# A change to a kernel

A Trainium2 kernel in raw Bass. Each change is traced through the code before it is run; then its result is given, and at the end why.

## The inputs

From the reference program:

~~~python
kernel_name = 'mk_seq_postln_d1_jaxref_r8_6d6125'
~~~

The reference program's inputs, by name, type and shape:

~~~text
L0_attn_x: float32 [16, 512, 128]
L0_attn_w_qkv: float32 [384, 128]
L0_attn_w_proj: float32 [128, 128]
L0_attn_q_norm_w: float32 [8]
L0_attn_k_norm_w: float32 [8]
L0_ffn_w_q: float32 [2048, 128]
L0_ffn_keys: float32 [8, 32, 2, 128]
L0_ffn_expert_down: float32 [1024, 128]
L0_ffn_expert_up: float32 [1024, 128]
L0_ffn_norm_w: float32 [128]
~~~

## The kernel

This version passes the check below. Parts that the changes do not touch are left out, as marked.

~~~python
import concourse.bass as bass
from concourse import mybir
from contextlib import ExitStack
from itertools import islice
class Signal:
    def __init__(self, sem, per_batch, seed=0):
        self.sem, self.per_batch, self.seed = sem, per_batch, seed
    def value(self, b, n):
        assert self.seed + n >= 1 or (isinstance(b, int) and b * self.per_batch + self.seed + n >= 1)
        return b * self.per_batch + (self.seed + n)
def attention_then_peer_layer(nc, x, w_qkv, w_proj, q_norm_w, k_norm_w, w_q, keys, expert_down, expert_up,
                              norm_w, rope_table, out):
    fp32, bf16, fp16, u16, i32 = (
        mybir.dt.float32, mybir.dt.bfloat16, mybir.dt.float16, mybir.dt.uint16, mybir.dt.int32)
    ALU, ACT, AX = mybir.AluOpType, mybir.ActivationFunctionType, mybir.AxisListType
    P = 128
    BATCH, T, D = x.shape
    NT = T // P
# ... lines 19 to 22 left out
    H, NK, TOPK = keys.shape[0], keys.shape[1], 8
    NEXP = expert_down.shape[0]
    NHI = NEXP // P
    NCAND = 20
# ... lines 27 to 34 left out
    with ctx:
        def sb(name, shape, dt):
            return ctx.enter_context(nc.sbuf_tensor(name, shape, dt))
# ... lines 38 to 41 left out
        ident = sb("ident", [P, P], fp32)
        ident_b = sb("ident_b", [P, P], bf16)
        causal = sb("causal", [P, P], bf16)
        cand_no = sb("cand_no", [P, NCAND, TOPK], u16)
        wqkvT = sb("wqkvT", [P, 3 * D], fp32)
        wprojT = sb("wprojT", [P, D], fp32)
        simW = sb("simW", [P, 2, H, NK], fp32)
# ... lines 49 to 73 left out
        r1 = xr
        stats = sb("stats", [P, NT, 6], fp32)
        mv = [sb("mv1", [P, NT, 2], fp32), sb("mv2", [P, NT, 2], fp32)]
        var = sb("var", [P, 2, NT], fp32)
        rs = sb("rs", [P, 2, NT], fp32)
        rs_t = sb("rs_t", [P, 2, NT], fp32)
        y_new = sb("y_new", [P, NT, D], fp32)
        y = sb("y", [P, NT, D], fp32)
        yi = sb("yi", [P, NT, D], fp32)
        oT = oTn = yi[:, :, :].rearrange("p t d -> p (t d)")
        sims = sb("sims", [P, 2, 2, H, NK], fp32)
        topv = sb("topv", [P, NT, 2, H, TOPK], fp32)
        topi = sb("topi", [P, NT, 2, H, TOPK], u16)
        i12 = sb("i12", [P, 2, H, TOPK], fp16)
        candv = sb("candv", [P, 2, H, NCAND], fp32)
# ... lines 89 to 99 stand in the diff
        hi_no = sb("hi_no", [P, 2 * NHI], u16)
        onehot = sb("onehot", [P, 2, P, P], bf16)
        hot_hi = sb("hot_hi", [P, P // 2, 2 * NHI], bf16)
        hi_flat = hot_hi[:, :, :].rearrange("p t c -> p (t c)")
        eint = hi_flat.bitcast(u16)[:, 0:512].rearrange("p (a t c) -> p a t c", a=2, c=2)
        wrest = hi_flat.bitcast(fp32)[:, 256:512].rearrange("p (a t) -> p a t", a=2)
        whot = sb("whot", [P, P, 3, 2 * NHI], bf16)
        hid = sb("hid", [P, NHI, T], fp32)
        tmp = onehot[:, :, :, :].rearrange("p a t c -> p (a t c)").bitcast(fp32)
        wq_raw = tmp[:, 0:2048].rearrange("p (g d) -> p g d", g=16)
        keys_raw = tmp[:, 2048:2560].rearrange("p (c s d) -> p c s d", c=2, s=2)
        keysT = tmp[:, 2560:3072]
        wqkv_raw = tmp[:, 3072:3456].rearrange("p (g d) -> p g d", g=3)
        wproj_raw = tmp[:, 3456:3584]
        down_raw = tmp[:, 3584:4608].rearrange("p (g d) -> p g d", g=8)
# ... lines 115 to 123 left out
        S = [pb("S0"), pb("S1")]
# ... lines 125 to 127 left out
        G = [pb("G0"), pb("G1")]
        def stacked(bank):
            return bank[:, :].bitcast(bf16).rearrange("p (j t) -> p j t", j=NPAIR)
# ... lines 131 to 134 left out
        def signal(name, per_batch, seed=0):
            return Signal(sem(name), per_batch, seed)
# ... lines 137 to 156 left out
        exp_done = signal("exp_done", NG * UNITS, 2)
        pv_done = signal("pv_done", NG, 1)
        oT_done = signal("oT_done", NG, 1)
        rden_done = signal("rden_done", NG)
        o_done = signal("o_done", NG)
        oTn_done = signal("oTn_done", 1)
        ln1 = signal("ln1", 5 + ROOT_STEPS, 5 + ROOT_STEPS)
        yi_done = signal("yi_done", 1)
        f_ready = signal("f_ready", 14)
        xn_done = signal("xn_done", 1)
        sims_done = signal("sims_done", NT, 1)
        topv_done = signal("topv_done", NT)
        top1_done = signal("top1_done", NT, 2)
        i12_done = signal("i12_done", NT)
        cand_done = signal("cand_done", NT, 1)
# ... lines 172 to 179 stand in the diff
        hot_done = signal("hot_done", 4)
        g_ready = signal("g_ready", 8)
        g_free = signal("g_free", 8, 2)
        ffn_ready = signal("ffn_ready", 1)
        ln2 = signal("ln2", 4, 3 * 4)
        root_alone = signal("root_alone", ROOT_STEPS)
        kept = signal("kept", 1, 1)
        out_ready = signal("out_ready", 1)
        seeded = [out_stored, sims_done, hid_done, kept, rot_done, stack_done, exp_done, pv_done, oT_done, ln1, dec, ln2, cand_done, top1_done, g_free]
        peak_ready = signal("peak_ready", NT * NH)
        peak_done = signal("peak_done", NT * NH)
        shift_steps = signal("shift_steps", 1 + 4 * NT)
        shift_turned = signal("shift_turned", NT)
        shift_added = signal("shift_added", NT)
        bound_steps = sem("bound_steps")
# ... lines 195 to 202 left out
        F_USES += [("sel", [(dec, 2)])]
# ... lines 204 to 206 left out
        def number(uses, use):
            return [name for name, _ in uses].index(use)
# ... lines 209 to 216 left out
            return S[number(C_USES, use) % 2]
        def c_filled(b, use):
            return c_ready.value(b, number(C_USES, use) + 1)
        def wait_c_empty(eng, b, use):
            i = number(C_USES, use) - 2
            if i < 0:
                eng.wait_ge(exp_done.sem, exp_done.value(b, 0))
            else:
                wait_read(eng, b, C_USES, i)
        def bank_f(use):
            return F[number(F_USES, use) % 2]
        def f_filled(b, use):
            return f_ready.value(b, number(F_USES, use) + 1)
        def wait_f_empty(eng, b, use):
            wait_read(eng, b, F_USES, number(F_USES, use) - 2)
# ... lines 232 to 239 stand in the diff
            loads = [
                (wq_raw, w_q.rearrange("(g p) d -> p g d", p=P)),
                (keys_raw, keys.rearrange("(c h) k s d -> (h k) c s d", c=2)),
                (wqkv_raw, w_qkv.rearrange("(g p) d -> p g d", p=P)),
                (wproj_raw, w_proj),
                (down_raw, expert_down.rearrange("(g p) d -> p g d", p=P)),
                (up[:, :, :], expert_up.rearrange("(g p) d -> p g d", p=P)),
                (normw[:, :], norm_w.rearrange("(p a) -> p a", a=1)),
                (qkw[:, 0, :], q_norm_w.rearrange("(a n) -> a n", a=1).to_broadcast([P, HD])),
                (qkw[:, 1, :], k_norm_w.rearrange("(a n) -> a n", a=1).to_broadcast([P, HD])),
                (rope[:, :, :, :], rope_table.rearrange("(t p) c d -> p t c d", p=P)),
            ]
            for dst, src in loads:
                sp.dma_start(dst, src).then_inc(w_loaded, 16)
            def load_xa(b):
# ... lines 255 to 282 left out
        def _(pool):
            pool.memset(ident[:, :], 0.0).then_inc(zero_done, 1)
            pool.memset(ident_b[:, :], 0.0).then_inc(zero_done, 1)
            pool.memset(causal[:, :], 0.0).then_inc(zero_done, 1)
            pool.wait_ge(zero_done, 3)
            for m in (ident, ident_b):
# ... lines 289 to 292 left out
            pool.iota(cand_no[:, :, :], pattern=[[1, NCAND], [0, TOPK]], base=0, channel_multiplier=0).then_inc(const_done, 1)
            pool.iota(lo_no[:, :], pattern=[[1, P]], base=0, channel_multiplier=0).then_inc(const_done, 1)
            for i in range(2):
                rows, own, other = slice(64 * i, 64 * i + 64), slice(NHI * i, NHI * i + NHI), slice(NHI - NHI * i, 2 * NHI - NHI * i)
                pool.wait_ge(const_done, 5 + 2 * i)
                pool.iota(hi_no[rows, own], pattern=[[P, NHI]], base=0, channel_multiplier=0).then_inc(const_done, 1)
                pool.wait_ge(const_done, 6 + 2 * i)
                pool.iota(hi_no[rows, other], pattern=[[0, NHI]], base=NEXP, channel_multiplier=0).then_inc(const_done, 1)
            pool.wait_ge(const_done, 9)
            def rotate(b, half):
                pool.wait_ge(qn_done.sem, qn_done.value(b, half + 1))
                pool.wait_ge(stack_done.sem, stack_done.value(b, half))
                for i in range(2):
                    for dst, tab in ((qk_a, cosw), (qk_u, sinw)):
                        w = tab[:, 2 * half + i].unsqueeze(2).to_broadcast([P, 2, NH, HD])
                        pool.tensor_tensor(dst[:, :, i], qk_n[:, :, i], w, ALU.mult).then_inc(rope_done.sem, 1)
                pool.wait_ge(rope_done.sem, rope_done.value(b, 4 * half + 4))
                a, u, r = (x[:, :, :, :, :].rearrange("p s t h d -> p (s t h) d") for x in (qk_a, qk_u, qk_r))
                pool.tensor_tensor(r[:, :, 0:4], a[:, :, 0:4], u[:, :, 4:8], ALU.subtract).then_inc(rot_done.sem, 1)
                pool.tensor_tensor(r[:, :, 4:8], a[:, :, 4:8], u[:, :, 0:4], ALU.add).then_inc(rot_done.sem, 1)
            def split(b, half):
                st = stack[:, :, :, :, :, :].rearrange("p s t h c d -> p (s t h) c d")
                u, r = (x[:, :, :, :, :].rearrange("p s t h d -> p (s t h) d") for x in (qk_u, qk_r))
                pool.wait_ge(first_done.sem, first_done.value(b, half + 1))
                pool.tensor_tensor(u, r, st[:, :, 2, :], ALU.subtract).then_inc(rest_done.sem, 1)
                pool.wait_ge(second_done.sem, second_done.value(b, half + 1))
                pool.tensor_tensor(st[:, 0:32, 4, :], u[:, 0:32], st[:, 0:32, 5, :], ALU.subtract)
                pool.tensor_tensor(st[:, 32:64, 0, :], u[:, 32:64], st[:, 32:64, 5, :], ALU.subtract)\
# ... lines 321 to 326 stand in the diff
                    last = pool.tensor_scalar(i12[:, side], topi[:, t, side], float(scale), None, ALU.mult)
                last.then_inc(i12_done.sem, 1)
                pool.wait_ge(i12_done.sem, i12_done.value(b, t + 1))
                last = None
                for dst, one, two in ((candv, topv[:, t, 0], topv[:, t, 1]), (cande, i12[:, 0], i12[:, 1])):
                    c = dst[:, t % 2]
                    pool.tensor_tensor(c[:, :, 0:8], one[:, :, 0:1].to_broadcast([P, H, 8]), two, ALU.add)
                    pool.tensor_tensor(c[:, :, 8:12], one[:, :, 1:2].to_broadcast([P, H, 4]), two[:, :, 0:4],
                                       ALU.add)
                    pool.tensor_tensor(c[:, :, 12:16].rearrange("p h (a b) -> p h a b", a=2),
                                       one[:, :, 2:4].unsqueeze(3).to_broadcast([P, H, 2, 2]),
                                       two[:, :, 0:2].unsqueeze(2).to_broadcast([P, H, 2, 2]), ALU.add)
                    last = pool.tensor_tensor(c[:, :, 16:20], one[:, :, 4:8],
                                              two[:, :, 0:1].to_broadcast([P, H, 4]), ALU.add)
                last.then_inc(cand_done.sem, 1)
# ... lines 342 to 351 stand in the diff
                pool.wait_ge(ln2.sem, ln2.value(b, 1 - ln2.per_batch))
                pass_wait(pool)
                pool.tensor_copy(y[:, :, :], y_new[:, :, :]).then_inc(kept.sem, 1)
            def iteration(b, late, older, nxt):
                if late is not None:
                    candidates(late, 0)
                    candidates(late, 1)
                    gather(late, 0)
                    candidates(late, 2)
                    gather(late, 1)
                    candidates(late, 3)
                    gather(late, 2)
                    gather(late, 3)
                if nxt is not None:
                    for half in range(2):
# ... lines 367 to 379 left out
        def _(act):
            act.wait_ge(w_loaded, 160)
            spare_in = normw[0:1, 0:1]
            def normed(b):
                act.wait_ge(f_ready.sem, f_filled(b, "xn"))
                bank = bank_f("xn")
                act.activation(xn[:, :], bank[:, :], ACT.Copy, scale=normw[:, 0:1]).then_inc(xn_done.sem, 1)
            def similarities(b, t):
                act.wait_ge(f_ready.sem, f_filled(b, f"sims{t}"))
                act.wait_ge(top1_done.sem, top1_done.value(b, t - 1))
                bank = bank_f(f"sims{t}")
                act.activation(sims[:, t % 2].rearrange("p s h k -> p (s h k)"), bank[:, :], ACT.Copy)\
                    .then_inc(sims_done.sem, 1)
            def hidden(b, c):
                act.wait_ge(f_ready.sem, f_filled(b, f"hid{c}"))
                bank = bank_f(f"hid{c}")
                act.activation(hid[:, c, :], bank[:, :], ACT.Gelu).then_inc(hid_done.sem, 1)
            def taken_qkv(b, t):
                act.wait_ge(c_ready.sem, c_filled(b, f"qkv{t}"))
                bank = bank_c(f"qkv{t}")
                act.wait_ge(rot_done.sem, rot_done.value(b, t // 2 * 2))
                sides = bank[:, 0:2 * D].rearrange("p (s h d) -> p s h d", s=2, h=NH)
                act.activation(qk_a[:, :, t % 2], sides, ACT.Square)
                act.activation(qk_n[:, :, t % 2], sides, ACT.Copy).then_inc(sq_done.sem, 1)
                act.activation(vp[:, t, :, 0:HD], bank[:, 2 * D:3 * D].rearrange("p (h d) -> p h d", h=NH), ACT.Copy)\
                    .then_inc(v_done.sem, 1)
            def first_parts(b, half):
                st = stack[:, :, :, :, :, :].rearrange("p s t h c d -> p (s t h) c d")
                r = qk_r[:, :, :, :, :].rearrange("p s t h d -> p (s t h) d").unsqueeze(2)\
                    .to_broadcast([P, 64, 3, HD])
# ... lines 410 to 412 left out
            def second_parts(b, half):
                st = stack[:, :, :, :, :, :].rearrange("p s t h c d -> p (s t h) c d")
                u = qk_u[:, :, :, :, :].rearrange("p s t h d -> p (s t h) d").unsqueeze(2)\
                    .to_broadcast([P, 64, 2, HD])
# ... lines 417 to 446 left out
            def iteration(b, late, older, nxt):
# ... lines 448 to 507 left out
        def _(pe):
# ... lines 509 to 512 left out
            for bank, quad in zip((S[0], S[1], OV, A), range(4)):
                for i in range(4):
                    last = nc.tensor.transpose(bank[:, i * P:(i + 1) * P], raw[4 * quad + i], ident[:, :])
                last.then_inc(set_tr, 1)
            pe.wait_ge(set_ev, 4)
            for s in range(2):
                for h in range(H):
                    col = (s * H + h) * NK
# ... lines 521 to 526 left out
            def transpose_x(b):
                pe.wait_ge(xa_loaded.sem, xa_loaded.value(b, 16))
                wait_c_empty(pe, b, "xT")
                for t in range(NT):
                    last = nc.tensor.transpose(bank_c("xT")[:, t * P:(t + 1) * P], xa[:, t, :], ident[:, :])
# ... lines 532 to 538 left out
            def transpose_stack(b, t):
                pe.wait_ge(stack_done.sem, stack_done.value(b, t // 2 + 1))
                for side, use in enumerate("QK"):
                    wait_c_empty(pe, b, f"{use}{t}")
                    st = stack[:, side, t % 2].rearrange("p (j h) s d -> p j (h s d)", h=2)
                    for j in range(NPAIR):
                        last = nc.tensor.transpose(stacked(bank_c(f"{use}{t}"))[:, j, :], st[:, j, :], ident_b[:, :])
                    last.then_inc(c_ready.sem, 1)
            def shift_by_maxima(b):
                pe.wait_ge(kT_done.sem, kT_done.value(b, NT))
                wait_a_empty(pe, b, "o0")
                for t in range(NT):
                    keys_up_to = (t + 1) * P
                    for h in range(NH):
# ... lines 553 to 555 left out
                        nc.tensor.matmul(A[:, 0:keys_up_to], qT[:, h // 2, t * P:keys_up_to],
                                         kT[h % 2][:, h // 2, 0:keys_up_to], start=True, stop=False,
                                         skip_group_check=True)
                        nc.tensor.matmul(A[:, t * P:keys_up_to], causal[:, :], ident_b[:, :], start=False,
                                         stop=True, skip_group_check=True).then_inc(peak_ready.sem, 1)
                pe.wait_ge(peak_done.sem, peak_done.value(b, NT * NH))
                for t in range(NT):
# ... lines 563 to 566 left out
                    for j in range(NPAIR):
                        last = nc.tensor.transpose(stacked(A)[:, j, :], st[:, j, :], ident_b[:, :])
                    last.then_inc(shift_turned.sem, 1)
                pe.wait_ge(shift_added.sem, shift_added.value(b, NT))
            def scores(b, g, units):
                if g == 0:
                    pe.wait_ge(kT_done.sem, kT_done.value(b, NT))
                for u in units:
# ... lines 575 to 577 left out
                    bank = S[n % 2]
                    for half, kc, col in SCORES[u % 5]:
                        pe_k = kT[half][:, j, kc * P:(kc + 1) * P]
                        nc.tensor.matmul(bank[:, col:col + T - kc * P], pe_k, qT[:, j, kc * P:T],
                                         start=True, stop=False, skip_group_check=True)
                        last = nc.tensor.matmul(bank[:, col:col + P], ident_b[:, :], causal[:, :],
                                                start=False, stop=True, skip_group_check=True)
                    last.then_inc(s_ready.sem, 1)
            def attend(b, g):
# ... lines 587 to 590 left out
                for kc in range(NT):
                    for i in range(4):
                        last = nc.tensor.matmul(
                            OV[32 * i:32 * i + HD + 1, kc * P:T], vp[:, kc, 4 * g + i, :],
                            prob[:, i, KC_AT[kc]:KC_AT[kc] + T - kc * P], start=(kc == 0), stop=(kc == NT - 1),
                            skip_group_check=True)
                last.then_inc(pv_done.sem, 1)
            def transpose_o(b, g):
                pe.wait_ge(oT_done.sem, oT_done.value(b, g + 1))
                wait_a_empty(pe, b, f"o{g}")
                for t in range(NT):
                    last = nc.tensor.transpose(A[:, t * P:(t + 1) * P], oT[:, t * P:(t + 1) * P], ident[:, :])
                last.then_inc(a_ready.sem, 1)
            def turn_outputs(b):
                pe.wait_ge(o_done.sem, o_done.value(b, NG))
                wait_a_empty(pe, b, "oTn")
                for t in range(NT):
                    last = nc.tensor.transpose(A[:, t * P:(t + 1) * P],
                                               o[:, t].rearrange("p h d -> p (h d)"), ident[:, :])
# ... lines 610 to 617 left out
            def project_similarities(b, t):
                bank = bank_f(f"sims{t}")
                wait_f_empty(pe, b, f"sims{t}")
                pe.wait_ge(xn_done.sem, xn_done.value(b, 1))
                nc.tensor.matmul(bank[:, :], xn[:, t * P:(t + 1) * P],
                                 simW[:, :, :, :].rearrange("p s h k -> p (s h k)"), start=True, stop=True)\
                    .then_inc(f_ready.sem, 1)
            def transpose_yi(b):
                bank = bank_f("xn")
                pe.wait_ge(yi_done.sem, yi_done.value(b, 1))
                wait_f_empty(pe, b, "xn")
                for t in range(NT):
                    last = nc.tensor.transpose(bank[:, t * P:(t + 1) * P], yi[:, t, :], ident[:, :])
                last.then_inc(f_ready.sem, 1)
            def hidden_products(b):
                for c in range(NHI):
                    bank = bank_f(f"hid{c}")
# ... lines 635 to 648 stand in the diff
            def weights(b, part):
                chunk, quarter = part // 4, part % 4
                pair, bank = chunk // 4, G[chunk % 2]
                if part % 8 == 0:
                    pe.wait_ge(hot_done.sem, hot_done.value(b, part // 8 + 1))
                if quarter == 0:
                    pe.wait_ge(g_free.sem, g_free.value(b, chunk - 1))
                for i in range(8 * quarter, 8 * quarter + 8):
                    t = chunk % 4 * 32 + i
                    for w_part in range(3):
                        last = nc.tensor.matmul(bank[:, 16 * i:16 * i + 16], onehot[:, pair, t, :],
                                                whot[:, t, w_part, :],
                                                start=(w_part == 0), stop=(w_part == 2))
                if quarter == 3:
                    last.then_inc(g_ready.sem, 1)
            def expert_outputs(b):
                pe.wait_ge(g_free.sem, g_free.value(b, 8))
                batches = min(3, BATCH - b) if isinstance(b, int) else 3
                pe.wait_ge(oT_done.sem, oT_done.value(b, NG * batches))
                for t in range(NT):
                    for c in range(NHI):
                        last = nc.tensor.matmul(OV[:, t * P:(t + 1) * P], hid[:, c, t * P:(t + 1) * P],
                                                up[:, c, :], start=(c == 0), stop=(c == NHI - 1))
                last.then_inc(ffn_ready.sem, 1)
            def iteration(b, late, older, nxt, shifted):
                for step in range(NG * UNITS):
                    g, u = step // UNITS, step % UNITS
                    if b is not None:
                        scores(b, g, [u])
# ... lines 678 to 688 stand in the diff
                    attend(b, NG - 1)
                if nxt is not None:
                    transpose_x(nxt)
                if b is not None:
                    transpose_o(b, NG - 1)
                if nxt is not None:
                    project_qkv(nxt, 0)
                    project_qkv(nxt, 1)
                if b is not None:
                    turn_outputs(b)
                    project_out(b)
                if nxt is not None:
                    project_qkv(nxt, 2)
                    project_qkv(nxt, 3)
                if older is not None:
                    expert_outputs(older)
                if late is not None:
                    hidden_products(late)
                if nxt is not None:
                    transpose_stack(nxt, 0)
                    transpose_stack(nxt, 1)
                if b is not None:
# ... lines 711 to 725 stand in the diff
            def layer(shifted):
                iteration(None, None, None, 0, shifted)
                iteration(0, None, None, 1, shifted)
                iteration(1, 0, None, 2, shifted)
                with nc.Fori(2, BATCH - 1, engines=bass.OrderedEngineSet([pe.engine]), hint_back_edge=True) as b:
                    iteration(b, b - 1, b - 2, b + 1, shifted)
                iteration(BATCH - 1, BATCH - 2, BATCH - 3, None, shifted)
                iteration(None, BATCH - 1, BATCH - 2, None, shifted)
                iteration(None, None, BATCH - 1, None, shifted)
            with pe.If(far_scores == 0):
                layer(False)
            with pe.If(far_scores != 0):
                layer(True)
        @block.vector
        def _(dve):
# ... lines 741 to 743 left out
            rows = stack[:, :, :, :, :, :].rearrange("p s t h c d -> p s (t h) (c d)")
            dve.memset(rows[:, 0, :, spare:], 0.0)
            dve.memset(rows[:, 1, :, spare + 3:], 0.0)
            dve.memset(rows[:, 1, :, spare:spare + 3], 1.0)
# ... lines 748 to 751 left out
            for tab, k in ((cosw, 0), (sinw, 1)):
                for s in range(2):
                    for half in range(2):
                        dve.scalar_tensor_tensor(
                            tab[:, :, s, 4 * half:4 * half + 4], rope[:, :, k, :], float(HD) ** 0.5,
                            qkw[:, s, 4 * half:4 * half + 4].unsqueeze(1).to_broadcast([P, NT, 4]),
                            ALU.mult, ALU.mult)
            dve.tensor_tensor(qkw_sq, qkw, qkw, ALU.mult).then_inc(bound_steps, 1)
# ... lines 760 to 762 left out
            dve.tensor_tensor(score_sq, pair_sq[:, 0, :], pair_sq[:, 1, :], ALU.mult).then_inc(bound_steps, 1)
            dve.wait_ge(bound_steps, 3)
            dve.tensor_reduce(most_sq, score_sq, AX.X, ALU.max).then_inc(bound_steps, 1)
# ... lines 766 to 778 left out
            def inverse_root(x, y, t, steps, b, n, beside=()):
                los = iter(beside)
                def step(instruction):
# ... lines 782 to 785 left out
                step(dve.tensor_scalar(yb, x.bitcast(i32), 1, None, ALU.logical_shift_right))
                dve.wait_ge(steps.sem, steps.value(b, n + 1))
                step(dve.tensor_scalar(yb, yb, -1.0, float(0x5F3759DF), ALU.mult, ALU.add))
                for k in range(n + 2, n + ROOT_STEPS, 3):
                    dve.wait_ge(steps.sem, steps.value(b, k))
                    step(dve.tensor_tensor(t, x, y, ALU.mult))
                    dve.wait_ge(steps.sem, steps.value(b, k + 1))
                    step(dve.scalar_tensor_tensor(t, t, -0.5, y, ALU.mult, ALU.mult))
                    dve.wait_ge(steps.sem, steps.value(b, k + 2))
                    step(dve.scalar_tensor_tensor(y, t, 1.5, y, ALU.add, ALU.mult))
                dve.wait_ge(steps.sem, steps.value(b, n + ROOT_STEPS))
            def normalise(b, half, older=None, beside=()):
# ... lines 798 to 800 left out
                dve.tensor_reduce(qk_ms[:, 0:64], groups(qk_a), AX.X, ALU.add).then_inc(ms_done.sem, 1)
                dve.wait_ge(ms_done.sem, ms_done.value(b, half + 1))
                dve.tensor_scalar(qk_ms[:, 0:64], qk_ms[:, 0:64], HD * RMS_EPS, None, ALU.add)\
# ... lines 804 to 806 left out
                if older is not None:
                    dve.wait_ge(ln2.sem, ln2.value(older, 4))
                    cols = 64 + NT
                inverse_root(qk_ms[:, 0:cols], qk_rs[:, 0:cols], qk_t[:, 0:cols], qroot, b, n + 1, beside)
                dve.tensor_tensor(groups(qk_n), groups(qk_n), qk_rs[:, 0:64].unsqueeze(2).to_broadcast([P, 64, HD]),
                                  ALU.mult).then_inc(qn_done.sem, 1)
            def shift_by_maxima(b):
                for n in range(NT * NH):
                    t, h = n // NH, n % NH
                    dve.wait_ge(peak_ready.sem, peak_ready.value(b, n + 1))
                    dve.tensor_reduce(peak[:, t, h:h + 1], A[:, 0:(t + 1) * P], AX.X, ALU.max)\
# ... lines 818 to 821 left out
                for t in range(NT):
# ... lines 823 to 826 left out
                    dve.tensor_scalar(first, peak[:, t, :], -1.0, None, ALU.mult).then_inc(shift_steps.sem, 1)
                    dve.wait_ge(shift_steps.sem, shift_steps.value(b, 2 + 4 * t))
                    dve.scalar_tensor_tensor(peak_rest[:, t, :], peak[:, t, :], -1.0, first, ALU.mult,
# ... lines 830 to 837 left out
                    dve.tensor_tensor(qt, qt, stacked(A), ALU.add).then_inc(shift_added.sem, 1)
            def normalise_o(b, g):
                if g == 0:
                    dve.wait_ge(out_stored.sem, out_stored.value(b, -32))
                dve.wait_ge(a_ready.sem, a_filled(b, f"o{g}"))
                heads = A[:, :].rearrange("p (t h c) -> p t h c", t=NT, h=4)
                dve.reciprocal(rden[:, :, :], heads[:, :, :, HD]).then_inc(rden_done.sem, 1)
                dve.wait_ge(rden_done.sem, rden_done.value(b, g + 1))
                dve.tensor_tensor(o[:, :, 4 * g:4 * g + 4, :], heads[:, :, :, 0:HD],
                                  rden[:, :, :].unsqueeze(3).to_broadcast([P, NT, 4, HD]), ALU.mult)\
                    .then_inc(o_done.sem, 1)
# ... lines 849 to 859 left out
            def norm1(b, beside=()):
                dve.wait_ge(a_ready.sem, a_filled(b, "proj"))
                dve.wait_ge(xr_loaded.sem, xr_loaded.value(b, 16))
                dve.tensor_tensor(r1[:, :, :].rearrange("p t d -> p (t d)"), A[:, :],
                                  xr[:, :, :].rearrange("p t d -> p (t d)"), ALU.add).then_inc(ln1.sem, 1)
                moments(r1, 0, ln1, b)
                dve.tensor_scalar(var[:, 0, :], mv[0][:, :, 1], LN_EPS, None, ALU.add)
                dve.tensor_scalar(var[:, 1, :], mv[0][:, :, 1], 1.0 + RMS_EPS, RMS_EPS * LN_EPS,
                                  ALU.mult, ALU.add).then_inc(ln1.sem, 1)
                dve.wait_ge(ln1.sem, ln1.value(b, 4))
                inverse_root(var[:, :, :], rs[:, :, :], rs_t[:, :, :], ln1, b, 4, beside)
                for t in range(NT):
                    last = dve.tensor_scalar(yi[:, t, :], r1[:, t, :], mv[0][:, t, 0:1], rs[:, 1, t:t + 1],
                                             ALU.subtract, ALU.mult)
                last.then_inc(yi_done.sem, 1)
            def norm1_rows(b):
                dve.wait_ge(kept.sem, kept.value(b, 0))
                for t in range(NT):
                    last = dve.tensor_scalar(y_new[:, t, :], r1[:, t, :], mv[0][:, t, 0:1], rs[:, 0, t:t + 1],
                                             ALU.subtract, ALU.mult)
                last.then_inc(ln1.sem, 1)
            def norm2(b):
# ... lines 882 to 884 left out
                dve.tensor_tensor(r2[:, :, :].rearrange("p t d -> p (t d)"), OV[:, :],
                                  y[:, :, :].rearrange("p t d -> p (t d)"), ALU.add).then_inc(ln2.sem, 1)
                moments(r2, 1, ln2, b)
                dve.tensor_scalar(qk_ms[:, 64:64 + NT], mv[1][:, :, 1], LN_EPS, None, ALU.add)\
# ... lines 889 to 893 left out
            def norm2_rows(b):
                for t in range(NT):
                    last = dve.tensor_scalar(r2[:, t, :], r2[:, t, :], mv[1][:, t, 0:1],
                                             qk_rs[:, 64 + t:65 + t], ALU.subtract, ALU.mult)
                last.then_inc(out_ready.sem, 1)
            def top_keys(b, t):
                dve.wait_ge(sims_done.sem, sims_done.value(b, t + 1))
                pass_wait(dve)
                for s in range(2):
                    for h in range(H):
# ... lines 904 to 907 left out
                for s in range(2):
                    for h in range(H):
                        last = dve.max_index(topi[:, t, s, h, :], topv[:, t, s, h, :], sims[:, t % 2, s, h, :])
                last.then_inc(top1_done.sem, 1)
            def top_pairs(b, t):
                if t == 0 and not (isinstance(b, int) and b + 1 >= BATCH):
                    dve.wait_ge(stack_done.sem, stack_done.value(b + 1, 2))
                dve.wait_ge(cand_done.sem, cand_done.value(b, t + 1))
                pass_wait(dve)
                for h in range(H):
                    last = dve.max(out=fsel[:, t, h, :], in_=candv[:, t % 2, h, :])
                last.then_inc(fsel_done.sem, 1)
                dve.wait_ge(fsel_done.sem, fsel_done.value(b, t + 1))
                pass_wait(dve)
                for h in range(H):
# ... lines 923 to 936 stand in the diff
                twice = lambda a: a.unsqueeze(2).to_broadcast([P, n, 2])
                pairs = lambda a: a.rearrange("p a t c -> p (a t) c")
                flat = lambda a: a.rearrange("p a t c -> p (a t c)")
                e, w = bank[:, 0:n], bank[:, n:2 * n]
                w0, w1, w2 = (pairs(wpart[:, i]) for i in range(3))
                rest = wrest[:, :, :].rearrange("p a t -> p (a t)")
                dve.wait_ge(f_ready.sem, f_filled(b, "sel"))
                dve.tensor_copy(pairs(eint[:, :, :, :]), twice(e))
                dve.tensor_scalar(w0, twice(w), 0.0, None, ALU.max).then_inc(dec.sem, 1)
                dve.wait_ge(dec.sem, dec.value(b, 1))
                dve.tensor_scalar(flat(elo[:, :, :, :]), flat(eint[:, :, :, :]), P - 1, None, ALU.bitwise_and)
                dve.tensor_scalar(flat(ehi[:, :, :, :]), flat(eint[:, :, :, :]), NEXP - P, None, ALU.bitwise_and)
                dve.scalar_tensor_tensor(rest, w, 0.0, w0[:, :, 0], ALU.max, ALU.subtract)\
                    .then_inc(dec.sem, 1)
                dve.wait_ge(dec.sem, dec.value(b, 2))
# ... lines 952 to 954 left out
            def one_hot(n):
                pair, t = n // 16, n % 16 * 8
                dims = [P, 8, P // 2, 2]
                lo = lo_no[:, :].rearrange("p (c i) -> p c i", i=2).unsqueeze(1).to_broadcast(dims)
                e = elo[:, pair, t:t + 8, :].unsqueeze(2).to_broadcast(dims)
                dve.tensor_tensor(onehot[:, pair, t:t + 8, :].rearrange("p t (c i) -> p t c i", i=2), lo, e,
                                  ALU.is_equal)
            def one_hots(ns):
                for n in ns:
                    one_hot(n)
            def weighted_one_hots(b, quarter):
                pair, t0 = quarter // 2, quarter % 2 * 64
                dims = [P, 64, NHI, 2]
                if quarter == 0:
                    dve.wait_ge(dec.sem, dec.value(b, 4))
                else:
                    dve.wait_ge(hot_done.sem, hot_done.value(b, quarter))
                hi = hi_no[:, :].rearrange("p (c i) -> p c i", i=2).unsqueeze(1).to_broadcast(dims)
                hot = hot_hi[:, :, :].rearrange("p t (c i) -> p t c i", i=2)
                dve.tensor_tensor(hot, hi, ehi[:, pair, t0:t0 + 64].unsqueeze(2).to_broadcast(dims),
                                  ALU.is_equal).then_inc(hi_done.sem, 1)
                dve.wait_ge(hi_done.sem, hi_done.value(b, quarter + 1))
                if quarter >= 2:
                    dve.wait_ge(g_ready.sem, g_ready.value(b, 2 * quarter - 2))
                for part in range(3):
                    last = dve.tensor_tensor(whot[:, t0:t0 + 64, part, :].rearrange("p t (c i) -> p t c i", i=2), hot,
                                             wpart[:, part, pair, t0:t0 + 64].unsqueeze(2).to_broadcast(dims),
                                             ALU.mult)
                last.then_inc(hot_done.sem, 1)
            def apply_weights(b, chunk):
                if chunk == 0:
                    dve.wait_ge(hid_done.sem, hid_done.value(b, NHI))
                dve.wait_ge(g_ready.sem, g_ready.value(b, chunk + 1))
                pair, t0 = chunk // 4, chunk % 4 * 32
                h = hid[:, :, :].rearrange("p c (a s t) -> p a s c t", a=2, s=2)[:, pair, :, :, t0:t0 + 32]
                g = G[chunk % 2][:, :].rearrange("p (t s c) -> p s c t", s=2, c=NHI)
                dve.tensor_tensor(h, g, h, ALU.mult).then_inc(g_free.sem, 1)
            def iteration(b, late, older, oldest, nxt, shifted):
                if oldest is not None:
                    norm2_rows(oldest)
                if late is not None:
# ... lines 996 to 1030 stand in the diff
                    decode(late)
                hot = (lambda first, last: range(first, last)) if late is not None else (lambda first, last: ())
# ... lines 1033 to 1042 stand in the diff
                    one_hots(hot(12, 14))
                if b is not None:
# ... lines 1045 to 1050 stand in the diff
                if nxt is not None:
                    normalise(nxt, 1, older, beside=hot(18, 20))
                else:
# ... lines 1054 to 1071 stand in the diff
                iteration(None, None, None, None, 0, shifted)
                iteration(0, None, None, None, 1, shifted)
                iteration(1, 0, None, None, 2, shifted)
                iteration(2, 1, 0, None, 3, shifted)
                with nc.Fori(3, BATCH - 1, engines=bass.OrderedEngineSet([dve.engine]), hint_back_edge=True) as b:
                    iteration(b, b - 1, b - 2, b - 3, b + 1, shifted)
                iteration(BATCH - 1, BATCH - 2, BATCH - 3, BATCH - 4, None, shifted)
                iteration(None, BATCH - 1, BATCH - 2, BATCH - 3, None, shifted)
                iteration(None, None, BATCH - 1, BATCH - 2, None, shifted)
                norm2_rows(BATCH - 1)
            with dve.If(far_scores == 0):
                layer(False)
            with dve.If(far_scores != 0):
                layer(True)
_INS = ["L0_attn_x", "L0_attn_w_qkv", "L0_attn_w_proj", "L0_attn_q_norm_w", "L0_attn_k_norm_w", "L0_ffn_w_q",
        "L0_ffn_keys", "L0_ffn_expert_down", "L0_ffn_expert_up", "L0_ffn_norm_w"]
# ... lines 1088 to 1105 left out
~~~

## The check

Each version is built for the chip and then run in the instruction-level simulator with its race detector on. The run must end, and the outputs must be finite and agree with the reference within bounds. A version can fail by a data race, a semaphore race, a deadlock, NaN or inf, wrong values, a read of memory that it has not written, or a refusal by the build. The simulator fills memory that was never written with NaN and refuses most reads of bytes that still belong to an earlier tile.

## Change 1, to the kernel above

~~~diff
--- before.py
+++ after.py
@@ -89,11 +89,10 @@
         cande = sb("cande", [P, 2, H, NCAND], fp16)
         fsel = sb("fsel", [P, NT, H, TOPK], fp32)
         psel = sb("psel", [P, 2, H, TOPK], u16)
-        gat = sb("gat", [P, 2, H, NCAND, TOPK], fp16)
-        qk_r = gat[:, :, :, :, :].rearrange("p a h c k -> p (a h c k)").bitcast(fp32)[:, 0:512]\
+        gat = sb("gat", [P, 2, NCAND, H, TOPK], fp16)
+        qk_r = gat[:, :, :, :, :].rearrange("p a c h k -> p (a c h k)").bitcast(fp32)[:, 0:512]\
             .rearrange("p (s t h d) -> p s t h d", s=2, t=2, h=NH)
-        esel = sb("esel", [P, NT, H * TOPK], fp32)
-        elo = esel[:, :, :].rearrange("p t k -> p (t k)").bitcast(u16).rearrange("p (a t c) -> p a t c", a=2, c=2)
+        elo = sb("elo", [P, 2, P, 2], u16)
         ehi = sb("ehi", [P, 2, P, 2], u16)
         wpart = sb("wpart", [P, 3, 2, P, 2], bf16)
         lo_no = sb("lo_no", [P, P], u16)
@@ -172,8 +171,8 @@
         fsel_done = signal("fsel_done", NT)
         top2_done = signal("top2_done", NT)
         hotc_done = signal("hotc_done", NT)
-        gat_done = signal("gat_done", 2 * NT)
-        esel_done = signal("esel_done", NT)
+        gat_done = signal("gat_done", NT)
+        numbers_turned = signal("numbers_turned", NT)
         hid_done = signal("hid_done", NHI, 2)
         dec = signal("dec", 4, 4)
         hi_done = signal("hi_done", 4)
@@ -232,8 +231,9 @@
         SCORES = [[(0, 0, 0)], [(0, 1, 0), (0, 3, 384)], [(0, 2, 0), (1, 2, 256)],
                   [(1, 0, 0)], [(1, 1, 0), (1, 3, 384)]]
         SIMS_UNIT = 4
+        NUMBER_STEPS = [12, 19, 26, 31]
         SELECTION_STEP = 34
-        WEIGHT_STEPS = list(range(1, 9)) + list(range(13, 29))
+        WEIGHT_STEPS = list(range(7, 15)) + list(range(17, 25))
         block = ctx.enter_context(nc.Block())
         @block.sync
         def _(sp):
@@ -321,6 +321,8 @@
                     .then_inc(stack_done.sem, 1)
             def candidates(b, t):
                 pool.wait_ge(top1_done.sem, top1_done.value(b, t + 1))
+                if t >= 2:
+                    pool.wait_ge(gat_done.sem, gat_done.value(b, t - 1))
                 pool.wait_ge(cand_done.sem, cand_done.value(b, t))
                 pass_wait(pool)
                 for side, scale in enumerate((NK, 1)):
@@ -342,10 +344,8 @@
             def gather(b, t):
                 pool.wait_ge(hotc_done.sem, hotc_done.value(b, t + 1))
                 g = gat[:, t % 2]
-                pool.tensor_tensor(g, g, cande[:, t % 2].unsqueeze(3).to_broadcast([P, H, NCAND, TOPK]), ALU.mult)\
-                    .then_inc(gat_done.sem, 1)
-                pool.wait_ge(gat_done.sem, gat_done.value(b, 2 * t + 1))
-                pool.tensor_tensor(g[:, :, 0:10], g[:, :, 0:10], g[:, :, 10:20], ALU.add)\
+                pool.tensor_tensor(g, g, cande[:, t % 2].rearrange("p h c -> p c h").unsqueeze(3)
+                                   .to_broadcast([P, NCAND, H, TOPK]), ALU.mult)\
                     .then_inc(gat_done.sem, 1)
             def keep_rows(b):
                 pool.wait_ge(ln1.sem, ln1.value(b, ln1.per_batch))
@@ -635,14 +635,21 @@
                     wait_f_empty(pe, b, f"hid{c}")
                     nc.tensor.matmul(bank[:, :], downT[:, c * P:(c + 1) * P], xn[:, :], start=True, stop=True)\
                         .then_inc(f_ready.sem, 1)
+            def turn_numbers(b, t):
+                rows = slice(t % 2 * 64, t % 2 * 64 + 64)
+                pe.wait_ge(gat_done.sem, gat_done.value(b, t + 1))
+                if t == 0:
+                    wait_f_empty(pe, b, "sel")
+                for c in range(NCAND):
+                    last = nc.tensor.matmul(bank_f("sel")[rows, t // 2 * P:(t // 2 + 1) * P], gat[:, t % 2, c].rearrange("p h k -> p (h k)"),
+                                            ident_b[:, :], start=(c == 0), stop=(c == NCAND - 1),
+                                            skip_group_check=True)
+                last.then_inc(numbers_turned.sem, 1)
             def transpose_selection(b):
                 bank = bank_f("sel")
-                pe.wait_ge(esel_done.sem, esel_done.value(b, NT))
-                wait_f_empty(pe, b, "sel")
+                pe.wait_ge(fsel_done.sem, fsel_done.value(b, NT))
                 for pair in range(2):
                     two = slice(2 * pair, 2 * pair + 2)
-                    nc.tensor.transpose(bank[:, pair * P:(pair + 1) * P],
-                                        esel[:, two, :].rearrange("p t k -> p (t k)"), ident[:, :])
                     last = nc.tensor.transpose(bank[:, (2 + pair) * P:(3 + pair) * P],
                                                fsel[:, two].rearrange("p t h k -> p (t h k)"), ident[:, :])
                 last.then_inc(f_ready.sem, 1)
@@ -678,11 +685,13 @@
                         if u == 1 and g:
                             attend(b, g - 1)
                     if older is not None and step in WEIGHT_STEPS:
-                        weights(older, 8 + WEIGHT_STEPS.index(step))
+                        weights(older, 16 + WEIGHT_STEPS.index(step))
                     if b is not None and u == UNITS - 1 and g:
                         transpose_o(b, g - 1)
                     if late is not None and u == SIMS_UNIT and g < 2:
                         project_similarities(late, 2 + g)
+                    if late is not None and step in NUMBER_STEPS:
+                        turn_numbers(late, NUMBER_STEPS.index(step))
                     if late is not None and step == SELECTION_STEP:
                         transpose_selection(late)
                 if b is not None:
@@ -711,15 +720,18 @@
                     transpose_yi(b)
                     project_similarities(b, 0)
                     project_similarities(b, 1)
+                if late is not None:
+                    for part in range(0, 8):
+                        weights(late, part)
                 if nxt is not None:
                     transpose_stack(nxt, 2)
                 if late is not None:
-                    for part in range(0, 4):
+                    for part in range(8, 12):
                         weights(late, part)
                 if nxt is not None:
                     transpose_stack(nxt, 3)
                 if late is not None:
-                    for part in range(4, 8):
+                    for part in range(12, 16):
                         weights(late, part)
                 if nxt is not None and shifted:
                     shift_by_maxima(nxt)
@@ -923,14 +935,12 @@
                     last = dve.max_index(psel[:, t % 2, h, :], fsel[:, t, h, :], candv[:, t % 2, h, :])
                 last.then_inc(top2_done.sem, 1)
                 dve.wait_ge(top2_done.sem, top2_done.value(b, t + 1))
-                dims = [P, H, NCAND, TOPK]
-                dve.tensor_tensor(gat[:, t % 2], psel[:, t % 2].unsqueeze(2).to_broadcast(dims),
-                                  cand_no[:, :, :].unsqueeze(1).to_broadcast(dims), ALU.is_equal)\
+                if t >= 2:
+                    dve.wait_ge(numbers_turned.sem, numbers_turned.value(b, t - 1))
+                dims = [P, NCAND, H, TOPK]
+                dve.tensor_tensor(gat[:, t % 2], psel[:, t % 2].unsqueeze(1).to_broadcast(dims),
+                                  cand_no[:, :, :].unsqueeze(2).to_broadcast(dims), ALU.is_equal)\
                     .then_inc(hotc_done.sem, 1)
-            def selected(b, t):
-                dve.wait_ge(gat_done.sem, gat_done.value(b, 2 * t + 2))
-                dve.tensor_reduce(esel[:, t, :].rearrange("p (h k) -> p h k", h=H),
-                                  gat[:, t % 2, :, 0:10, :].rearrange("p h c k -> p h k c"), AX.X, ALU.add).then_inc(esel_done.sem, 1)
             def decode(b):
                 bank = bank_f("sel")
                 n = 2 * P
@@ -996,35 +1006,28 @@
                     norm1_rows(late)
                 if older is not None:
                     weighted_one_hots(older, 2)
-                    apply_weights(older, 2)
                 if late is not None:
                     top_pairs(late, 0)
                     top_keys(late, 2)
                 if older is not None:
-                    apply_weights(older, 3)
                     weighted_one_hots(older, 3)
                 if late is not None:
                     top_pairs(late, 1)
-                    selected(late, 0)
                     top_keys(late, 3)
-                if b is not None:
-                    normalise_o(b, 0)
                 if older is not None:
                     apply_weights(older, 4)
+                if b is not None:
+                    normalise_o(b, 0)
                 if late is not None:
                     top_pairs(late, 2)
-                    selected(late, 1)
                 if older is not None:
                     apply_weights(older, 5)
                 if late is not None:
                     top_pairs(late, 3)
-                    selected(late, 2)
                 if b is not None:
                     normalise_o(b, 1)
                 if older is not None:
                     apply_weights(older, 6)
-                if late is not None:
-                    selected(late, 3)
                 if older is not None:
                     apply_weights(older, 7)
                 if late is not None:
@@ -1033,10 +1036,12 @@
                 one_hots(hot(0, 5))
                 if b is not None:
                     normalise_o(b, 2)
-                one_hots(hot(5, 9))
+                one_hots(hot(5, 8))
+                if late is not None:
+                    weighted_one_hots(late, 0)
                 if b is not None:
                     normalise_o(b, 3)
-                one_hots(hot(9, 12))
+                one_hots(hot(8, 12))
                 if nxt is not None:
                     normalise(nxt, 0, beside=hot(12, 14))
                 else:
@@ -1045,6 +1050,8 @@
                     norm1(b, beside=hot(14, 16))
                 else:
                     one_hots(hot(14, 16))
+                if late is not None:
+                    weighted_one_hots(late, 1)
                 one_hots(hot(16, 18))
                 if older is not None:
                     norm2(older)
@@ -1054,18 +1061,21 @@
                     one_hots(hot(18, 20))
                     if older is not None:
                         norm2_root(older)
-                one_hots(hot(20, 32))
-                if late is not None:
-                    weighted_one_hots(late, 0)
-                    weighted_one_hots(late, 1)
+                one_hots(hot(20, 28))
+                if late is not None:
+                    apply_weights(late, 0)
+                one_hots(hot(28, 30))
+                if late is not None:
+                    apply_weights(late, 1)
                 if b is not None:
                     top_keys(b, 0)
                 if late is not None:
-                    apply_weights(late, 0)
+                    apply_weights(late, 2)
+                one_hots(hot(30, 32))
                 if b is not None:
                     top_keys(b, 1)
                 if late is not None:
-                    apply_weights(late, 1)
+                    apply_weights(late, 3)
                 if nxt is not None and shifted:
                     shift_by_maxima(nxt)
             def layer(shifted):
~~~

### Trace

1. Hunks in order.
- `gat` becomes `[P, 2, NCAND, H, TOPK]`, `qk_r` is still cut from its first 512 fp32, `esel` goes, and `elo` gets its own buffer.
- `gat_done` drops to NT per batch, `esel_done` goes, and `numbers_turned` is new.
- `NUMBER_STEPS` is new and `WEIGHT_STEPS` has 16 entries.
- Pool `candidates` gains a wait, and `gather` loses its add.
- PE gains `turn_numbers` into the "sel" F bank; `transpose_selection` turns only `fsel`.
- PE moves weight parts 0..15 to the iteration tail and 16..31 to the steps.
- DVE `top_pairs` gains a wait and new shapes; `selected` goes.
- DVE `weighted_one_hots(late, 0/1)`, `apply_weights` 0..3 and the one-hots move.

2. Space and aliases. H*TOPK = 64, taken from `esel` and the 64-row slices, so H = 8. `gat` stays 2*20*64*2 = 5120 bytes. `esel` was 4*64*4 = 1024 bytes, and the new `elo` is 2*128*2*2 = 1024. No growth. `qk_r` takes 2048 bytes of slot 0, whose size is 2560.

3. Shapes. `psel[:, t % 2].unsqueeze(1)` is [P,1,8,8], and `cand_no.unsqueeze(2)` is [P,20,1,8]; both broadcast to [P,20,8,8]. `cande` viewed as "p c h" has free steps 1, 20, 0: three free dims. `gat[:, t % 2, c]` flattened is a contiguous [128,64]. Against `ident_b` [128,128] it gives [64,128], which is the size of `rows` by P columns. All fit.

4. Values. Does the sum on PE equal the old reduce plus transpose? Only one of 20 planes is nonzero per (h,k); `cande` holds expert numbers below NEXP. `NHI` = 8 follows from hi_no giving 16 columns per `bank[:, 16*i:16*i+16]`, so NEXP = 1024 and fp16 holds each number exactly. Products with 1.0 add up in fp32. Old row order was (t k) within a pair, column block = pair; the new one is rows `t % 2 * 64`, columns `t // 2 * P`. The same layout reaches `decode`.

5. Operand kinds. The stationary operand is fp16, the moving one bf16. Both are 2-byte floats; the Trainium skill does not say that a mix is refused, nor that it is allowed. This is a leftover build risk, not a finding.

6. Accumulation bits. t=0 writes partitions 0-63 (quadrants 0,1), t=1 writes 64-127, t=2 writes 0-63 at columns 128-255. The Trainium skill (PSUM) states that a first matmul clears bits over the bank times the written quadrants, not the data. Group t=0 has finished its 20 matmuls before t=2 starts on the in-order PE, so its data stays. The fp32 transposes into columns 256-511 likewise leave columns 0-255 alone. No two groups are open together.

7. F bank. f_ready counts 14 per batch: xn, four sims, sel, eight hid. By PE issue order sel follows sims3, so its index is 5, and it shares a bank with sims2 (index 3). The F_USES lines that prove this are partly left out. `wait_f_empty(pe, b, "sel")` at t == 0 waits for the reader of sims2. sims3 at step 14 goes to the other bank, between turns 0 and 1. Its f_ready still precedes that of sel, because `turn_numbers` increments only `numbers_turned`. `decode` reads after the final transpose's f_ready, and PE completes matmuls in order, so all four turns are covered.

8. `gat` slots. t=2 rewrites slot 0 after `numbers_turned.value(b, 1)`, turn 0; t=3 rewrites slot 1 after value 2. For t=0 and 1 of the next batch, DVE has already passed `decode`, whose f_ready follows turns 2 and 3. `qk_r` over slot 0: does Pool `rotate(nxt)` overwrite it while PE still reads turn 2? `rotate` waits `qn_done`, which comes from `normalise(nxt, 0)`, placed after `decode(late)`. Closed through f_ready. The opposite direction keeps `stack_done.value(b + 1, 2)` at t == 0.

9. `cande`. The removed inner wait left `gather(t-2)` and `candidates(t)` as neighbours on Pool; the new `gat_done.value(b, t - 1)` asks 1 at t=2, 2 at t=3. Issue order is c0, c1, g0, c2, g1, c3, so both gathers precede. Over a batch edge, candidates wait `top1_done`, set by DVE after the previous `decode`, itself after all gathers. `fsel` at step 34 is covered by `fsel_done.value(b, NT)`.

10. Loop of waits at the steps. UNITS is 10: g < 2 with SIMS_UNIT gives steps 4 and 14.
- Step 7: part 16 needs hot_done 3, from DVE's first block, which needs g_ready 2; parts 0..7 ran in the previous iteration. It also needs g_free for chunk 2, applied there too.
- Step 12: turn 0 needs gather 0, hence `top_pairs(late, 0)`, which needs nothing from this iteration's PE. It also needs ACT's read of sims2, filled at step 4; ACT's issue order is left out.
- Step 17: chunk 6 needs apply 4, behind `top_keys(late, 3)` (step 14) and g_ready 5 (step 10).
- Step 19: turn 1 needs gather 1, behind candidates 2 and `top_keys(late, 2)`. transpose_o(b, 0) is issued earlier in the same step.
- Step 21: chunk 7 needs apply 5, behind `normalise_o(b, 0)` (step 19), `numbers_turned` 1, g_ready 6 (step 14).
- Step 26 needs `top_pairs` 2; step 31 needs `top_pairs` 3, which needs turn 1 at step 19, and stands before `normalise_o(b, 1)`.
- Step 34 then follows. No cycle in the printed lines.

11. Iteration tail. Part 0 needs hot_done 1: one-hots 0..7 (tokens 0-63) precede `weighted_one_hots(late, 0)`. Part 8 needs hot_done 2: one-hots 8..15 precede it. Chunk 0 asks g_free 8b+1, chunk 1 asks 8b+2, both met by the earlier batch. Chunk 2 waits for apply 0, which needs only parts 0..3; chunk 3 waits for apply 1. Apply 2 needs parts 8..11, behind `transpose_stack(nxt, 2)`, which waits on Pool and ACT work. `top_keys(b, 1)` comes after apply 2, and of `top1_done` `similarities(b, 1)` asks only `top1_done.value(b, 0)`, met by the previous batch. No DVE-PE circle appears.

12. Overwrites. `whot[0:64]` for late q0 is written after apply 5 and 7 waited g_ready 6 and 8 of older; q1 likewise. q3 waits g_ready 4. `onehot` pair 0 is rewritten after that same g_ready 4, pair 1 after 8. `hot_hi` aliases `eint` and `wrest`; q0 waits dec 4, after their last reader. `elo` and `ehi` are rewritten by `decode` after older's readers on DVE. One-hots 30..31 are written before the next iteration's q2 raises hot_done 3.

13. Ends. In the iteration with late = BATCH-1 and b None, the step loop still runs, so turns and selection occur; the `stack_done` wait is skipped, but the previous late already waited for batch BATCH-1. `older` = BATCH-1 runs parts 16..31 and applies 4..7 last: eight g_free per batch. `Signal` assertions hold: `numbers_turned` and `gat_done` values are asked only from 1 up, and g_free's lowest is 2-1 = 1.

14. Weighing. No race, cycle or wrong layout is traced. Remaining doubt: the fp16-by-bf16 matmul and ACT's unseen order near step 12. The riskiest new access is PE reading `gat` slot 0 while `qk_r` shares it, closed by `qn_done` behind `decode`'s `dve.wait_ge(f_ready.sem, f_filled(b, "sel"))`. The forecast is a pass.

Verdict before the run: it passes the check (chance of passing: 83 in 100).

### Result

The version passed the check. It also gave the right result on a Trainium2 chip.

## Why change 1 passed

A near version deadlocked:

~~~text
DeadlockException: Deadlock detected!
simulate(): machine quiescent with 46 timeline(s) still parked — deadlock:
  core 0 I-1120: parked on SemWait { wait: SyncWait { sync_type: semaphore, id: 127, ant_name: Some("s_ready"), wait_mode: sem_ge_reg, wait_value: None, wait_reg: Some("Activation_tmp_1117") }, receive_overhead_ns: 8 }
  core 0 I-14453: parked on SemWait { wait: SyncWait { sync_type: semaphore, id: 111, ant_name: Some("a_ready"), wait_mode: sem_ge_imm, wait_value: Some(13), wait_reg: None }, receive_overhead_ns: 7 }
[cut]
~~~

From that version to this one:

~~~diff
--- before.py
+++ after.py
@@ -1015,8 +1015,8 @@
                     top_pairs(late, 1)
                     top_keys(late, 3)
-                if b is not None:
-                    normalise_o(b, 0)
                 if older is not None:
                     apply_weights(older, 4)
+                if b is not None:
+                    normalise_o(b, 0)
                 if late is not None:
                     top_pairs(late, 2)
~~~

The weakest spot is where `normalise_o(b, 0)` stands against `apply_weights(older, 4)` on the Vector queue. `WEIGHT_STEPS` puts part 24, the first of chunk 6, at step 17. There the Tensor engine waits `g_free.value(b, 5)`, which is 8b+7: two seeds and five applies in the batch, so chunks 0 to 4 must be applied. `transpose_o(b, 0)` comes at step 19 (with `UNITS` 10, a left-out line), after that wait on the same in-order queue.

In this version `apply_weights(older, 4)` comes first. It needs `g_ready` 5, raised at step 10, so step 17 proceeds, step 19 raises `a_ready`, and `normalise_o(b, 0)` runs.

The near version swaps the two calls. The Vector engine then waits `a_ready` for an output that step 19 produces, and the Tensor engine stops at step 17 for the apply behind that wait. The message fits: one instruction is parked on `a_ready` at 13, likely `o0` of batch 2 if a batch raises six, which is the first batch with an `older`. The Activation wait on `s_ready` is likely downstream. The Tensor engine's own entry is not among the lines shown.

The deciding rule is code: an in-order queue must not wait for work that another queue issues only after this queue's own later increment.

The trace in hindsight. One step is too narrow: step 11 says apply 0 "needs only parts 0..3", but `apply_weights` at chunk 0 also waits `hid_done.value(b, NHI)`. That does no harm, since the Tensor engine issues `hidden_products(late)` before those parts. Step 10 decided it: "Step 17: chunk 6 needs apply 4" and the apply behind `normalise_o(b, 0)` being only number 5, wanted at step 21. Recounted, both hold: part 24 at step 17, part 28 at step 21, `g_ready` 5 at step 10 and 6 at step 14.

Step 14 named the shared `gat` bytes as riskiest, though this order was the tighter spot. The run settles the fp16-by-bf16 matmul of step 5, on the chip too, and the unseen Activation order of step 10. Step 10's `UNITS` of 10 and step 7's `F_USES` order rested on left-out lines.

To carry over. When work is moved among in-order queues, list for each blocking wait the step at which the other queue issues the producer, and check that no earlier wait on that queue needs an increment placed after the blocked instruction.
